# Finale pipeline: the per-batch means are computed one batch ahead, and the self-loop ReLU is placed earlier on ScalarE

A Trainium2 kernel in raw Bass, reviewed for correctness before it was run.

## The reference

~~~python
import numpy as np
import jax
import jax.numpy as jnp
def _softmax(x, axis=-1):
    return jax.nn.softmax(x, axis=axis)
def _gelu(x):
    return jax.nn.gelu(x, approximate=True)
def _silu(x):
    return jax.nn.silu(x)
def _sigmoid(x):
    return jax.nn.sigmoid(x)
def _layernorm(x, axis=-1, eps=1e-05):
    m = jnp.mean(x, axis=axis, keepdims=True)
    v = jnp.var(x, axis=axis, keepdims=True)
    return (x - m) / jnp.sqrt(v + eps)
def _scatter_add(tgt, idx, src, axis=0):
    return tgt.at[idx].add(src)
def _segment_sum(src, seg, n):
    return jax.ops.segment_sum(src, seg, n)
kernel_name = 'mk_gnn_preln_d1_gnn_r8_a548f8'
def setup_inputs(seed: int=0):
    np.random.seed(seed)
    _w = jnp.asarray
    def _rec_inputs():
        import jax
        import jax.numpy as jnp
        _gk = jax.random.key(seed)
        x = -0.0002117 + 1 * jax.random.normal(jax.random.fold_in(_gk, 1), (6250, 256), jnp.float32)
        _s = jax.random.randint(jax.random.fold_in(_gk, 2), (100000,), 0, 6250, jnp.int32)
        _d = jax.random.randint(jax.random.fold_in(_gk, 3), (100000,), 0, 6250, jnp.int32)
        _loop = jnp.arange(6250, dtype=jnp.int32)
        src = jnp.concatenate([_s, _d, _loop])
        dst = jnp.concatenate([_d, _s, _loop])
        _o = jnp.argsort(dst, stable=True)
        src = src[_o]
        dst = dst[_o]
        edge_attr_32 = jax.random.uniform(jax.random.fold_in(_gk, 12), (206250, 32), jnp.float32, 0.0, 1)
        return (x, src, dst, edge_attr_32)
    x, src, dst, edge_attr_32 = _rec_inputs()
    def _L0_gnn_setup():
        import jax, jax.numpy as jnp
        import numpy as np
        N = 12500
        E = 200000
        D_NODE = 256
        D_MSG = 128
        D_RBF = 32
        H = 8
        D_HEAD = D_MSG // H
        key = jax.random.key(seed)
        ks = jax.random.split(key, 12)
        x = jax.random.normal(ks[0], (N, D_NODE), dtype=jnp.float32)
        rbf = jax.random.uniform(ks[1], (E, D_RBF), dtype=jnp.float32)
        dst = jax.random.randint(ks[2], (E,), 0, N)
        r = jax.random.randint(ks[3], (E,), 1, N)
        src = (dst + r) % N
        edge_index = jnp.stack([src, dst]).astype(jnp.int64)
        batch = jnp.zeros((N,), dtype=jnp.int64)
        s = 0.05
        W_n2m = jax.random.normal(ks[4], (D_MSG, D_NODE), dtype=jnp.float32) * s
        W_r2m = jax.random.normal(ks[5], (D_MSG, D_RBF), dtype=jnp.float32) * s
        Wl = jax.random.normal(ks[6], (D_MSG, D_MSG), dtype=jnp.float32) * s
        bl = jnp.zeros((D_MSG,), dtype=jnp.float32)
        Wr = jax.random.normal(ks[7], (D_MSG, D_MSG), dtype=jnp.float32) * s
        br = jnp.zeros((D_MSG,), dtype=jnp.float32)
        We = jax.random.normal(ks[8], (D_MSG, D_MSG), dtype=jnp.float32) * s
        att = jax.random.normal(ks[9], (H, D_HEAD), dtype=jnp.float32) * s
        bias = jnp.zeros((D_MSG,), dtype=jnp.float32)
        W_m2n = jax.random.normal(ks[10], (D_NODE, D_MSG), dtype=jnp.float32) * s
        return {'x': x, 'rbf': rbf, 'edge_index': edge_index, 'batch': batch, 'W_n2m': W_n2m, 'W_r2m': W_r2m, 'Wl': Wl, 'bl': bl, 'Wr': Wr, 'br': br, 'We': We, 'att': att, 'bias': bias, 'W_m2n': W_m2n}
    _L0_gnn_all = _L0_gnn_setup()
    _L0_gnn_in = {k: v for k, v in _L0_gnn_all.items() if k in ('W_n2m', 'W_r2m', 'Wl', 'bl', 'Wr', 'br', 'We', 'att', 'bias', 'W_m2n')}
    del _L0_gnn_all
    return {'x': x, 'src': src, 'dst': dst, 'edge_attr_32': edge_attr_32, 'L0_gnn_W_n2m': _L0_gnn_in['W_n2m'], 'L0_gnn_W_r2m': _L0_gnn_in['W_r2m'], 'L0_gnn_Wl': _L0_gnn_in['Wl'], 'L0_gnn_bl': _L0_gnn_in['bl'], 'L0_gnn_Wr': _L0_gnn_in['Wr'], 'L0_gnn_br': _L0_gnn_in['br'], 'L0_gnn_We': _L0_gnn_in['We'], 'L0_gnn_att': _L0_gnn_in['att'], 'L0_gnn_bias': _L0_gnn_in['bias'], 'L0_gnn_W_m2n': _L0_gnn_in['W_m2n']}
def reference(x, src, dst, edge_attr_32, L0_gnn_W_n2m, L0_gnn_W_r2m, L0_gnn_Wl, L0_gnn_bl, L0_gnn_Wr, L0_gnn_br, L0_gnn_We, L0_gnn_att, L0_gnn_bias, L0_gnn_W_m2n):
    import jax
    import jax.numpy as jnp
    def _L0_gnn_ref(x, rbf, edge_index, batch, W_n2m, W_r2m, Wl, bl, Wr, br, We, att, bias, W_m2n):
        import jax, jax.numpy as jnp
        import numpy as np
        N = 12500
        E = 200000
        D_NODE = 256
        D_MSG = 128
        D_RBF = 32
        H = 8
        D_HEAD = D_MSG // H
        n = x.shape[0]
        h, d = att.shape
        xm = x @ W_n2m.T
        ea = rbf @ W_r2m.T
        src, dst = (edge_index[0], edge_index[1])
        deg = jax.ops.segment_sum(jnp.ones((ea.shape[0],), ea.dtype), dst, num_segments=n)
        loop_attr = jax.ops.segment_sum(ea, dst, num_segments=n) / jnp.maximum(deg, 1.0)[:, None]
        loop_idx = jnp.arange(n, dtype=src.dtype)
        src_f = jnp.concatenate([src, loop_idx])
        dst_f = jnp.concatenate([dst, loop_idx])
        ea_f = jnp.concatenate([ea, loop_attr], axis=0)
        xl = (xm @ Wl.T + bl).reshape(n, h, d)
        xr = (xm @ Wr.T + br).reshape(n, h, d)
        e = (ea_f @ We.T).reshape(-1, h, d)
        u = jax.nn.leaky_relu(xl[src_f] + xr[dst_f] + e, 0.2)
        logits = jnp.einsum('ehd,hd->eh', u, att)
        mx = jax.ops.segment_max(logits, dst_f, num_segments=n)
        p = jnp.exp(logits - mx[dst_f])
        denom = jax.ops.segment_sum(p, dst_f, num_segments=n)
        alpha = p / denom[dst_f]
        msg = xl[src_f] * alpha[:, :, None]
        out = jax.ops.segment_sum(msg, dst_f, num_segments=n).reshape(n, h * d) + bias
        return out @ W_m2n.T
    edge_index = jnp.stack([src, dst])
    batch0 = jnp.zeros((6250,), jnp.int32)
    h = jnp.maximum(_layernorm(x, axis=-1), 0.0)
    x = x + _L0_gnn_ref(h, edge_attr_32, edge_index, batch0, L0_gnn_W_n2m, L0_gnn_W_r2m, L0_gnn_Wl, L0_gnn_bl, L0_gnn_Wr, L0_gnn_br, L0_gnn_We, L0_gnn_att, L0_gnn_bias, L0_gnn_W_m2n)
    return x
_drawn_inputs = setup_inputs
def setup_inputs(seed=0):
    import zlib
    import numpy as np
    out = dict(_drawn_inputs(seed))
    spreads = {'L0_gnn_bl': (0.0, 0.1), 'L0_gnn_br': (0.0, 0.8), 'L0_gnn_bias': (0.0, 0.1)}
    factors = {'edge_attr_32': 8.0,
     'L0_gnn_W_r2m': 8.0,
     'L0_gnn_Wr': 8.0,
     'L0_gnn_We': 8.0,
     'L0_gnn_att': 8.0}
    for name, (base, spread) in spreads.items():
        noise = np.random.default_rng([zlib.crc32(name.encode()), seed]).standard_normal(out[name].shape)
        drawn = base * np.exp(spread * noise) if base else spread * noise
        out[name] = jnp.asarray(drawn.astype(out[name].dtype))
    for name, factor in factors.items():
        out[name] = (out[name] * factor).astype(out[name].dtype)
    return out
~~~

## The kernel before

This version passed the check below.

Parts that the change does not touch are left out, as marked.

~~~python
from contextlib import ExitStack
import numpy as np
import concourse.bass as bass
from concourse import mybir
FP32, BF16, I32 = mybir.dt.float32, mybir.dt.bfloat16, mybir.dt.int32
ALU, ACT, AX = mybir.AluOpType, mybir.ActivationFunctionType, mybir.AxisListType
P = 128
N, D_NODE, D_MSG, D_RBF, HEADS = 6250, 256, 128, 32, 8
D_HEAD = D_MSG // HEADS
E = 206250
TILES = 4
GROUP = TILES * P
SPLIT = 2
PIECE = GROUP // SPLIT
PT = TILES // SPLIT
PIECES = -(-E // PIECE)
OVERLAP = PIECES * PIECE - E
WINDOWS = -(-N // P)
LAST_ROWS = N - (WINDOWS - 1) * P
STEPS = -(-(PIECES + WINDOWS - 1) // SPLIT)
PARTS = 3
HC = D_HEAD + 2
MSG = HEADS * HC
CNT = MSG + 1
AGG = CNT + D_RBF
BIG = 2.0 ** 100
FAR = -2.0 ** 99
NO_NODE = 1 << 20
NO_ROW = WINDOWS * P
EPS = 1e-5
SLOPE = 0.2
RING = 24
SRING = 8
MRING = 3
UNROLL = 48
BATCH = 8
BATCHES = -(-STEPS // BATCH)
MASK_ROWS = BATCHES * BATCH
WALK = SPLIT * MASK_ROWS
META_ROWS = WALK - (WINDOWS - 1)
CHUNKS = -(-MASK_ROWS // P)
LAG = BATCH + 9
ROWS = BATCH * HEADS
SEQ = 2 * SPLIT * BATCH + 1
MASK = PIECE + 1
FIRST = MASK
LAST = FIRST + PIECE
MASKS = LAST + PIECE + 3
XCHUNKS = 6
WRING = 4
FB = 7
FBATCH = WINDOWS // FB
assert FB * FBATCH == WINDOWS
def sweep(eng, start, lo, hi, end, ring, unroll):
    rounds = (hi - lo) // unroll
# ... lines 56 to 64 left out
def one(k):
    return slice(k, k + 1) if isinstance(k, int) else bass.DynSlice(k, 1)
def entries(nc, engine, tab, k, top):
    at_k = slice(SPLIT * k, SPLIT * k + SPLIT) if isinstance(k, int) else bass.DynSlice(SPLIT * k, SPLIT)
    _, values = nc.values_load_multi_w_load_instructions(
        tab[0:1, at_k], engines=[engine], min_val=0, max_val=top,
        skip_runtime_bounds_check_because="the prologue counts the walk's windows and edges within these bounds")
    return values
# ... lines 73 to 82 left out
def gat_kernel(nc, x, src, dst, edge_attr, W_n2m, W_r2m, Wl, bl, Wr, br, We, att, bias, W_m2n, out):
    xl_table = nc.dram_tensor("xl_table", (WINDOWS * P + 1, D_MSG), FP32, kind="Internal").ap()
    meta_dram = nc.dram_tensor("meta_dram", (META_ROWS, 3, PIECE), I32, kind="Internal").ap()
    slot_dram = nc.dram_tensor("slot_dram", (MASK_ROWS, GROUP), BF16, kind="Internal").ap()
    masks_dram = nc.dram_tensor("masks_dram", (WALK, MASKS), BF16, kind="Internal").ap()
    with ExitStack() as ctx:
        def sb(name, shape, dt=FP32):
            return ctx.enter_context(nc.sbuf_tensor(name, shape, dt))
# ... lines 91 to 106 left out
        banks = ctx.enter_context(nc.psum_tensor("banks", [P, 8, 512], FP32))
# ... lines 108 to 116 left out
def prologue(nc, banks, xl_table, meta_dram, slot_dram, masks_dram, inputs,
# ... lines 118 to 124 left out
    with ExitStack() as ctx:
        def sb(name, shape, dt=FP32):
            return ctx.enter_context(nc.sbuf_tensor(name, shape, dt))
        def sem(name):
            return ctx.enter_context(nc.semaphore(name))
# ... lines 130 to 300 left out
        def _(act):
# ... lines 302 to 338 left out
            for w, s, _ in sweep(act, -2, WRING, WINDOWS - 2, WINDOWS, WRING, WRING):
                if inside(w + 2, WINDOWS):
                    if inside(w, WINDOWS):
                        act.wait_ge(hT_done, w + 1)
                    nc.scalar.activation(h[:, s % 2], at(x_sb, w + 2), ACT.Relu, bias=shift[:, one(w + 2)],
                                         scale=rstd[:, one(w + 2)]).then_inc(h_ready, 1)
                if inside(w + 1, WINDOWS):
                    act.wait_ge(hT_done, w + 2)
# ... lines 347 to 415 left out
        def _(dve):
# ... lines 417 to 453 left out
            dve.wait_ge(col_ready, 2)
            nc.vector.tensor_tensor(piece_col[:], entry_col[:], win_col[:], ALU.subtract).then_inc(piece_ready, 2)
            nc.vector.tensor_scalar(plus_base[:], win_col[:], float(P), None, ALU.mult).then_inc(base_ready, 1)
            nc.vector.tensor_scalar(minus_base[:], win_col[:], -float(P), None, ALU.mult).then_inc(base_ready, 1)
# ... lines 458 to 461 left out
            nc.vector.tensor_copy(win_tab[:], walk[0:1, 0]).then_inc(tabs_ready, 1)
            nc.vector.tensor_tensor(walk[0:1, 1], iota_s[0:1, :], walk[0:1, 0], ALU.subtract).then_inc(walk_done, 1)
            dve.wait_ge(walk_done, 3)
            nc.vector.tensor_scalar(edge_tab[:], walk[0:1, 1], float(PIECE), float(E - PIECE), ALU.mult, ALU.min
# ... lines 466 to 483 left out
            def masks_of(to, of, n):
# ... lines 485 to 489 left out
                dve.wait_ge(runs_ready, n)
                nc.vector.tensor_scalar(start, start, -BIG, None, ALU.mult).then_inc(starts_ready, 1)
                dve.wait_ge(starts_ready, n)
                inner, back = start[:, 1:PIECE], start[:, PIECE - 1:0:-1]
# ... lines 494 to 531 left out
            for w, s, r in sweep(dve, 0, WRING, WINDOWS - 2, WINDOWS + 2, WRING, WRING):
# ... lines 533 to 539 left out
                if inside(w - 1, WINDOWS):
                    dve.wait_ge(hi_ready, w)
                    nc.vector.tensor_tensor(rest[:, (s - 1) % WRING], lr_sb[:, (s - 1) % WRING, D_MSG:],
                                            parts_of(xr_parts, w - 1, 0), ALU.subtract).then_inc(rest_ready, 1)
                if inside(w - 2, WINDOWS):
                    dve.wait_ge(mid_ready, w - 1)
                    nc.vector.tensor_tensor(parts_of(xr_parts, w - 2, 2), rest[:, (s - 2) % WRING],
                                            parts_of(xr_parts, w - 2, 1), ALU.subtract).then_inc(lo_ready, 1)
def edge_loop(nc, banks, xl_table, slot_dram, masks_dram, edge_attr,
              xr_parts, ident, ident16, ones, iota_n, node_of, att_pad, Wc2, minus_slot, src_tab, win_tab, edge_tab,
              acc):
    with ExitStack() as ctx:
        def sb(name, shape, dt=FP32):
            return ctx.enter_context(nc.sbuf_tensor(name, shape, dt))
        def sem(name):
            return ctx.enter_context(nc.semaphore(name))
# ... lines 556 to 592 left out
        FULL, GATHERED = SPLIT * 16, TILES * 16
# ... lines 594 to 603 left out
        SET_UP, ACC_PARTS = 4, 7
        TICK, Z = 3, 5
        first, last_turn = -2, STEPS + LAG + 1
        looped = (4 * BATCH - 1, STEPS - 2)
        FORTH, BACK, ENDS, CHAIN, SPREAD, RAISE, TURN, SCALE, RESCALE = 1, 2, 3, 4, 5, 6, 7, 8, 9
# ... lines 609 to 617 left out
        def _(sp):
            for k, s, r in sweep(sp, 0, 4 * BATCH, STEPS, MASK_ROWS, UNROLL, UNROLL):
                if inside(k, STEPS):
# ... lines 621 to 626 left out
                    if inside(k - SRING, STEPS):
                        sp.wait_ge(ohT_ready, k - SRING + 1)
                    sp.dma_start(slot_bc[:, s % SRING], slot_dram[one(k)].broadcast_to([P, GROUP])
                                 ).then_inc(slots_in[s % SRING], 16)
                b, at_m = r * (UNROLL // BATCH) + s // BATCH, s // BATCH % MRING
                if s % BATCH == 0 and inside(b - MRING, BATCHES):
                    sp.wait_ge(last_ready, b - MRING + 1)
                for h in range(SPLIT):
                    at_row = h * ROWS + s % BATCH * HEADS
                    sp.dma_start(masks[at_row:at_row + HEADS, at_m],
                                 masks_dram[one(SPLIT * k + h)].broadcast_to([HEADS, MASKS])).then_inc(masks_in[at_m], 16)
        @block.gpsimd
        def _(pool):
# ... lines 640 to 740 left out
        def _(act):
            for k, s, r in sweep(act, first, *looped, last_turn, UNROLL, UNROLL):
# ... lines 743 to 747 left out
                if has(b):
                    act.wait_ge(spread_done, b + 1)
                    if inside(b - 1, BATCHES):
                        act.wait_ge(node_saved, 2 * b)
                        node = last_node[:, ((s - SCALE) // BATCH - 2) % 3]
                        nc.scalar.activation(factor[:], factor_ps, ACT.Identity, bias=node[:, 1:2], scale=node[:, 0:1]
                                             ).then_inc(factor_ready, 1)
                    else:
                        nc.scalar.activation(factor[:], factor_ps, ACT.Copy).then_inc(factor_ready, 1)
                m = s - LAG + 1
                if inside(k - LAG + 1, STEPS):
# ... lines 759 to 764 left out
                    if inside(k - LAG - 1, STEPS):
                        act.wait_ge(agg_done, TICK * (k - LAG))
                    nc.scalar.activation(onehot[:, m % 2], distance[:], ACT.Relu, scale=-1.0, bias=1.0
                                         ).then_inc(oh_ready, TICK)
                if inside(k, STEPS):
                    for h in range(SPLIT):
                        act.wait_ge(z_done, Z * k + (2, Z)[h])
                        if inside(k - 1, STEPS):
                            act.wait_ge(u_ready, Z * (k - 1) + (2, Z)[h])
                        nc.scalar.activation(relu[:, h], z_ps[h], ACT.Relu, scale=1.0 - SLOPE).then_inc(relu_ready, 2 + h)
                if inside(k + 1, STEPS):
                    act.wait_ge(rbfT_done, k + 2)
# ... lines 777 to 794 left out
        def _(dve):
            nc.vector.memset(msg[:, :, :, MSG:CNT], 1.0).then_inc(set_up, 1)
            nc.vector.memset(seq_max[:], -BIG).then_inc(set_up, 1)
            nc.vector.memset(seq_cut[:], -BIG).then_inc(set_up, 1)
            nc.vector.memset(seq_in[:], -BIG).then_inc(set_up, 1)
            dve.wait_ge(set_up, SET_UP)
            for k, s, r in sweep(dve, first, *looped, last_turn, UNROLL, UNROLL):
# ... lines 802 to 808 left out
                    if inside(k - 2, STEPS):
                        dve.wait_ge(z_done, Z * (k - 1))
                    if (s + 2) % BATCH == 3:
                        b = r * (UNROLL // BATCH) + (s + 2) // BATCH
                        if inside(b - 1, BATCHES):
                            dve.wait_ge(node_saved, 2 * b)
                    nc.vector.tensor_scalar(onehotT[:, n], slot_bc[:, q], node_of[:], None, ALU.is_equal
                                            ).then_inc(ohT_ready, 1)
                    if (s + 2) % BATCH == BATCH - 1:
                        b = r * (UNROLL // BATCH) + (s + 2) // BATCH
                        dve.wait_ge(ohT_ready, k + 3)
                        if inside(b - 3, BATCHES):
                            dve.wait_ge(factor_ready, b - 1)
                        node, column = last_node[:, (s + 2) // BATCH % 3], onehotT[:, n, GROUP - 1:GROUP]
                        nc.vector.tensor_copy(node[:, 0:1], column).then_inc(node_saved, 1)
                        nc.vector.tensor_scalar(node[:, 1:2], column, -1.0, 1.0, ALU.mult, ALU.add
                                                ).then_inc(node_saved, 1)
                if inside(a, STEPS):
                    w_sum = entries(nc, mybir.EngineType.DVE, win_tab, a, WINDOWS - 1)
                if inside(a, STEPS):
                    if isinstance(a, int) and a == 0:
                        dve.wait_ge(acc_zero, ACC_PARTS)
                    if (s - LAG - 1) % BATCH == 0:
                        b = r * (UNROLL // BATCH) + (s - LAG - 1) // BATCH
                        if inside(b - 1, BATCHES):
                            dve.wait_ge(rescaled, b)
                    for h in range(SPLIT):
                        dve.wait_ge(agg_done, TICK * a + (1, TICK)[h])
                        if inside(a - 1, STEPS) or h:
                            dve.wait_ge(added, TICK * a + h)
                        nc.vector.tensor_tensor(at(acc, w_sum[h]), at(acc, w_sum[h]), U_ps[h], ALU.add
                                                ).then_inc(added, 1 + h)
                m = s - LAG + 1
                if inside(k - LAG + 1, STEPS):
                    row = slice(m % BATCH * HEADS, (m % BATCH + 1) * HEADS)
                    if m % BATCH == 0:
                        b = r * (UNROLL // BATCH) + (s - LAG + 1) // BATCH
                        dve.wait_ge(wT_done, b + 1)
                    if inside(k - LAG - 1, STEPS):
                        dve.wait_ge(agg_done, TICK * (k - LAG))
                    to = msg[:, m % 2, :, 0:MSG].rearrange("p t (h c) -> p t h c", c=HC)
                    nc.vector.tensor_tensor(to[:, :, :, 0:D_HEAD],
                                            xl_g[:, m % RING].rearrange("p t (h d) -> p t h d", d=D_HEAD),
                                            w_ps[:, :, row].unsqueeze(3).broadcast_to([P, TILES, HEADS, D_HEAD]),
                                            ALU.mult).then_inc(msg_ready, TICK - 1)
                    nc.vector.tensor_copy(to[:, :, :, D_HEAD:HC], wm_ps[:, :, row]).then_inc(msg_ready, 1)
                if inside(k, STEPS):
                    for h in range(SPLIT):
                        dve.wait_ge(relu_ready, Z * k + (2, Z)[h])
                        if h == 0 and inside(k - 2, STEPS):
                            dve.wait_ge(L_done, k - 1)
                        nc.vector.scalar_tensor_tensor(out=uT[:, s % 2, h * PIECE:(h + 1) * PIECE], in0=z_ps[h],
                                                       scalar=SLOPE, in1=relu[:, h], op0=ALU.mult, op1=ALU.add
                                                       ).then_inc(u_ready, 2 + h)
                b = batch_at(s, r, FORTH)
                if has(b):
                    par, at_m = (s - FORTH) // BATCH % 2 ^ 1, ((s - FORTH) // BATCH - 1) % MRING
                    rounds = r * (UNROLL // BATCH // MRING) + ((s - FORTH) // BATCH - 1) // MRING + 1
                    dve.wait_ge(L_done, min(b * BATCH + BATCH, STEPS) if isinstance(b, int) else b * BATCH + BATCH)
                    dve.wait_ge(masks_in[at_m], rounds * BATCH * SPLIT * 16)
                    nc.vector.tensor_tensor_scan(forth[:], masks[:, at_m, 0:PIECE], LT_ps[par], -BIG, ALU.add, ALU.max
                                                 ).then_inc(forth_done, 1)
                b = batch_at(s, r, BACK)
                if has(b):
                    at_m = ((s - BACK) // BATCH - 1) % MRING
                    dve.wait_ge(forth_done, b + 1)
                    nc.vector.tensor_tensor_scan(run_max[:, ::-1], masks[:, at_m, PIECE:0:-1], forth[:, ::-1], -BIG,
                                                 ALU.add, ALU.max).then_inc(run_done, 1)
                b = batch_at(s, r, CHAIN)
                if has(b):
                    par = (s - CHAIN) // BATCH % 2 ^ 1
                    found, old, new = by_head(seq_in[:]), by_head(seq_max[:, 1 - par]), by_head(seq_max[:, par])
                    nc.vector.tensor_copy(found[:, :, 0:1], old[:, :, SEQ - 1:SEQ]).then_inc(seq_ready, 1)
                    dve.wait_ge(seq_ready, 3 * b + 3)
                    nc.vector.tensor_tensor_scan(seq_forth[:], seq_cut[:, 0:HEADS * SEQ], seq_in[:], -BIG, ALU.add,
                                                 ALU.max).then_inc(seq_half, 1)
                    dve.wait_ge(seq_half, b + 1)
                    nc.vector.tensor_tensor_scan(seq_max[:, par, ::-1], seq_cut[:, HEADS * SEQ:0:-1],
                                                 seq_forth[:, ::-1], -BIG, ALU.add, ALU.max).then_inc(seq_done, 1)
                    dve.wait_ge(seq_done, b + 1)
                    for e in (0, 1):
                        nc.vector.tensor_copy(end_row[:, e].rearrange("o (h k d) -> o d k h", h=SPLIT, k=BATCH),
                                              new[:, :, 1 + e:SEQ:2].rearrange("o d (k h) -> o d k h", h=SPLIT)
                                              ).then_inc(ends_listed, 1)
                    nc.vector.tensor_tensor(fall[:], old[:, :, SEQ - 1], new[:, :, 0], ALU.subtract
                                            ).then_inc(fall_ready, 1)
                b = batch_at(s, r, RAISE)
                if has(b):
                    par, at_m = (s - RAISE) // BATCH % 2 ^ 1, ((s - RAISE) // BATCH - 1) % MRING
                    dve.wait_ge(ends_ready, b + 1)
                    nc.vector.scalar_tensor_tensor(out=forth[:], in0=masks[:, at_m, FIRST:FIRST + PIECE],
                                                   scalar=ends[:, 0:1], in1=run_max[:], op0=ALU.add, op1=ALU.max
                                                   ).then_inc(firsts_raised, 1)
                    dve.wait_ge(firsts_raised, b + 1)
                    nc.vector.scalar_tensor_tensor(out=run_max[:], in0=masks[:, at_m, LAST:LAST + PIECE],
                                                   scalar=ends[:, 1:2], in1=forth[:], op0=ALU.add, op1=ALU.max
                                                   ).then_inc(run_ready, 1)
                    dve.wait_ge(run_ready, b + 1)
                    nc.vector.tensor_tensor(low[:], LT_ps[par], run_max[:], ALU.subtract).then_inc(below_ready, 1)
                    nc.vector.scalar_tensor_tensor(out=last_max[:], in0=masks[:, at_m, 1:MASK], scalar=-1.0 / BIG,
                                                   in1=run_max[:], op0=ALU.mult, op1=ALU.mult).then_inc(last_ready, 1)
                b = batch_at(s, r, RESCALE)
                if has(b) and inside(b - 1, BATCHES):
                    dve.wait_ge(factor_ready, b + 1)
                    dve.wait_ge(added, TICK * (a + 1))
                    last = acc[:, one(w_sum[SPLIT - 1]), 0:MSG].rearrange("p a (h c) -> p (a h) c", c=HC)
                    nc.vector.tensor_tensor(last, last, factor[:].unsqueeze(2).broadcast_to([P, HEADS, HC]), ALU.mult
                                            ).then_inc(rescaled, 1)
def finale(nc, banks, x, xl_table, xr_parts, ident, ident16, att_bc, Wc, W_outT, bias_col, acc, out):
    with ExitStack() as ctx:
        def sb(name, shape, dt=FP32):
            return ctx.enter_context(nc.sbuf_tensor(name, shape, dt))
        def sem(name):
            return ctx.enter_context(nc.semaphore(name))
        x_in = sb("x_in", [P, 2, FB, D_NODE])
        xl_in = sb("xl_in", [P, 2, FB, D_MSG])
        deg = sb("deg", [P, FB])
        inv_deg = sb("inv_deg", [P, FB])
        mean = sb("mean", [P, FB, D_RBF])
        meanT = sb("meanT", [P, FB, P])
        missing = sb("missing", [P, FB])
        node_max = sb("node_max", [P, FB, HEADS])
        z = sb("z_loop", [P, FB, D_MSG])
        relu_z = sb("relu_z", [P, FB, D_MSG])
        u = sb("u_loop", [P, FB, D_MSG])
        u_att = sb("u_att_loop", [P, FB, D_MSG])
        loop_logit = sb("loop_logit", [P, FB, HEADS])
        top = sb("top", [P, FB, HEADS])
        falls = sb("falls", [P, 2, FB, HEADS])
        weights = sb("weights", [P, 2, FB, HEADS])
        total_old = sb("total_old", [P, FB, HEADS])
        total = sb("total", [P, FB, HEADS])
        inv_total = sb("inv_total", [P, FB, HEADS])
        shares = sb("shares", [P, 2, FB, HEADS])
        old = sb("old", [P, 2, FB, D_MSG])
        own = sb("own", [P, 2, FB, D_MSG])
        gatT = sb("gatT", [P, FB, P])
        result = sb("result", [P, 2, FB, D_NODE])
        (deg_done, missing_done, inv_done, node_max_done, mean_done, meanT_done, meanT_ready, z_done, z_added, relu_done,
         u_done, att_done, logit_done, top_done, falls_done, weights_done, told_done, total_done, itotal_done,
         shares_done, old_done, own_done, gatT_done, gatT_ready, y_done, result_ready, tail_loaded, meanT_zero) = map(sem, (
             "deg_done", "missing_done", "inv_done", "node_max_done", "mean_done", "meanT_done", "meanT_ready",
             "zl_done", "z_added", "relul_done", "ul_done", "attl_done", "logitl_done", "top_done", "falls_done", "weights_done",
             "told_done", "total_done", "itotal_done", "shares_done", "old_done", "own_done", "gatT_done",
             "gatT_ready", "y_done", "result_ready", "tail_loaded", "meanT_zero"))
        xl_loaded, x_loaded = ([sem(f"{name}_loaded{i}") for i in (0, 1)] for name in ("xl", "x"))
        written = [sem(f"written{i}") for i in (0, 1)]
        block = ctx.enter_context(nc.Block())
        T_ps = banks[:, 0:2].rearrange("p b (w d) -> p (b w) d", d=P)
        z_ps = banks[:, 2:4].rearrange("p b (w d) -> p (b w) d", d=D_MSG)
        y_ps = banks[:, 4:8].rearrange("p b (w d) -> p (b w) d", d=D_NODE)
        halves = ((0, 4), (4, FB))
        @block.sync
        def _(sp):
            def rows(table, b, n=FB):
                return table[b * (FB * P):b * (FB * P) + n * P, :].rearrange("(w p) d -> p w d", p=P)
            def load_x(b):
                whole = FB if b < FBATCH - 1 else FB - 1
                sp.dma_start(x_in[:, b % 2, 0:whole], rows(x, b, whole)).then_inc(x_loaded[b % 2], 16)
                if b == FBATCH - 1:
                    sp.dma_start(x_in[0:LAST_ROWS, b % 2, FB - 1], x[N - LAST_ROWS:N, :]).then_inc(tail_loaded, 16)
            for b in (0, 1):
                sp.dma_start(xl_in[:, b], rows(xl_table, b)).then_inc(xl_loaded[b], 16)
            for b in (0, 1):
                load_x(b)
            for b in range(FBATCH):
                if b + 2 < FBATCH:
                    sp.wait_ge(own_done, b + 1)
                    sp.dma_start(xl_in[:, b % 2], rows(xl_table, b + 2)).then_inc(xl_loaded[b % 2], 16)
                sp.wait_ge(result_ready, 2 * (b + 1))
                whole = FB if b < FBATCH - 1 else FB - 1
                sp.dma_start(rows(out, b, whole), result[:, b % 2, 0:whole]).then_inc(written[b % 2], 16)
                if b + 2 < FBATCH:
                    load_x(b + 2)
            sp.dma_start(out[N - LAST_ROWS:N, :], result[0:LAST_ROWS, (FBATCH - 1) % 2, FB - 1]
                         ).then_inc(written[(FBATCH - 1) % 2], 16)
            for i in (0, 1):
                sp.wait_ge(written[i], 16 * (len(range(i, FBATCH, 2)) + (i == (FBATCH - 1) % 2)))
        @block.gpsimd
        def _(pool):
            nc.gpsimd.memset(meanT[:], 0.0).then_inc(meanT_zero, 1)
        @block.tensor
        def _(pe):
            for b in range(-1, FBATCH):
                n = b + 1
                if n < FBATCH:
                    pe.wait_ge(mean_done, n + 1)
                    if b >= 1:
                        pe.wait_ge(gatT_ready, b)
                    for i in range(FB):
                        mm = nc.tensor.transpose(T_ps[0:D_RBF, i], mean[:, i], ident[:])
                    mm.then_inc(meanT_done, 1)
                    if n:
                        pe.wait_ge(z_added, n)
                    for lo, hi in halves:
                        for part in range(PARTS):
                            nc.tensor.matmul(z_ps[:, lo:hi], ident16[:], xr_parts[:, n * FB + lo:n * FB + hi, part],
                                             start=part == 0, stop=False)
                    pe.wait_ge(meanT_ready, n + 1)
                    for i in range(FB):
                        mm = nc.tensor.matmul(z_ps[:, i], meanT[:, i], Wc[:], start=False, stop=i + 1 in (4, FB))
                    mm.then_inc(z_done, 1)
                if b >= 0:
                    pe.wait_ge(old_done, b + 1)
                    pe.wait_ge(own_done, b + 1)
                    pe.wait_ge(meanT_ready, min(n + 1, FBATCH))
                    for i in range(FB):
                        nc.tensor.matmul(T_ps[:, i], old[:, b % 2, i], ident[:], start=True, stop=False)
                        mm = nc.tensor.matmul(T_ps[:, i], own[:, b % 2, i], ident[:], start=False, stop=True)
                    mm.then_inc(gatT_done, 1)
                    pe.wait_ge(gatT_ready, b + 1)
                    if b:
                        pe.wait_ge(result_ready, 2 * b)
                    for lo, hi in halves:
                        for i in range(lo, hi):
                            mm = nc.tensor.matmul(y_ps[:, i], gatT[:, i], W_outT[:], start=True, stop=True)
                        mm.then_inc(y_done, 1)
        @block.scalar
        def _(act):
            for b in range(-1, FBATCH):
                n = b + 1
                if n < FBATCH:
                    act.wait_ge(meanT_done, n + 1)
                    if n == 0:
                        act.wait_ge(meanT_zero, 1)
                    nc.scalar.activation(meanT[0:D_RBF], T_ps[0:D_RBF, 0:FB], ACT.Copy).then_inc(meanT_ready, 1)
                if b >= 0:
                    act.wait_ge(gatT_done, b + 1)
                    if b:
                        act.wait_ge(y_done, 2 * b)
                    nc.scalar.activation(gatT[:], T_ps[:, 0:FB], ACT.Identity, bias=bias_col[:]).then_inc(gatT_ready, 1)
                if n < FBATCH:
                    act.wait_ge(z_added, n + 1)
                    if n:
                        act.wait_ge(u_done, n)
                    nc.scalar.activation(relu_z[:], z[:], ACT.Relu, scale=1.0 - SLOPE).then_inc(relu_done, 1)
                if n < FBATCH:
                    act.wait_ge(falls_done, 2 * n + 2)
                    nc.scalar.activation(weights[:], falls[:], ACT.Exp).then_inc(weights_done, 1)
        @block.vector
        def _(dve):
            def heads(ap):
                return ap.rearrange("p w (h d) -> p w h d", h=HEADS)
            def spread(ap):
                return ap.unsqueeze(3).broadcast_to([P, FB, HEADS, D_HEAD])
            def of(b):
                return acc[:, b * FB:(b + 1) * FB]
            def sums_of(b):
                return of(b)[:, :, 0:MSG].rearrange("p w (h c) -> p w h c", c=HC)
            def means(n):
                if n:
                    dve.wait_ge(meanT_done, n)
                nc.vector.tensor_scalar(deg[:], of(n)[:, :, MSG], 1.0, None, ALU.max).then_inc(deg_done, 1)
                nc.vector.tensor_scalar(missing[:], of(n)[:, :, MSG], 1.0, -1.0, ALU.min, ALU.add
                                        ).then_inc(missing_done, 1)
                dve.wait_ge(deg_done, n + 1)
                nc.vector.reciprocal(inv_deg[:], deg[:]).then_inc(inv_done, 1)
                dve.wait_ge(inv_done, n + 1)
                nc.vector.tensor_tensor(mean[:], of(n)[:, :, CNT:AGG],
                                        inv_deg[:].unsqueeze(2).broadcast_to([P, FB, D_RBF]), ALU.mult
                                        ).then_inc(mean_done, 1)
                dve.wait_ge(missing_done, n + 1)
                nc.vector.scalar_tensor_tensor(
                    out=node_max[:], in0=missing[:].unsqueeze(2).broadcast_to([P, FB, HEADS]), scalar=BIG,
                    in1=sums_of(n)[:, :, :, HC - 1], op0=ALU.mult, op1=ALU.add).then_inc(node_max_done, 1)
            def results(b):
                for half, (lo, hi) in enumerate(halves):
                    dve.wait_ge(y_done, 2 * b + half + 1)
                    if half == 0:
                        dve.wait_ge(x_loaded[b % 2], (b // 2 + 1) * 16)
                        if b >= 2:
                            dve.wait_ge(written[b % 2], (b // 2) * 16)
                    if half and b == FBATCH - 1:
                        dve.wait_ge(tail_loaded, 16)
                    nc.vector.tensor_tensor(result[:, b % 2, lo:hi], y_ps[:, lo:hi], x_in[:, b % 2, lo:hi], ALU.add
                                            ).then_inc(result_ready, 1)
            for b in range(-1, FBATCH):
                n = b + 1
                if n < FBATCH:
                    means(n)
                if b >= 0:
                    dve.wait_ge(weights_done, b + 1)
                    nc.vector.tensor_tensor(total_old[:], sums_of(b)[:, :, :, D_HEAD], weights[:, 0], ALU.mult
                                            ).then_inc(told_done, 1)
                    dve.wait_ge(told_done, b + 1)
                    nc.vector.tensor_tensor(total[:], total_old[:], weights[:, 1], ALU.add).then_inc(total_done, 1)
                    dve.wait_ge(total_done, b + 1)
                    nc.vector.reciprocal(inv_total[:], total[:]).then_inc(itotal_done, 1)
                    dve.wait_ge(itotal_done, b + 1)
                    nc.vector.tensor_tensor(shares[:], weights[:],
                                            inv_total[:].unsqueeze(1).broadcast_to([P, 2, FB, HEADS]), ALU.mult
                                            ).then_inc(shares_done, 1)
                    dve.wait_ge(shares_done, b + 1)
                    if b >= 2:
                        dve.wait_ge(gatT_done, b - 1)
                    nc.vector.tensor_tensor(heads(old[:, b % 2]), sums_of(b)[:, :, :, 0:D_HEAD], spread(shares[:, 0]),
                                            ALU.mult).then_inc(old_done, 1)
                    dve.wait_ge(xl_loaded[b % 2], (b // 2 + 1) * 16)
                    nc.vector.tensor_tensor(heads(own[:, b % 2]), heads(xl_in[:, b % 2]), spread(shares[:, 1]),
                                            ALU.mult).then_inc(own_done, 1)
                if n < FBATCH:
                    dve.wait_ge(z_done, n + 1)
                    dve.wait_ge(xl_loaded[n % 2], (n // 2 + 1) * 16)
                    if n:
                        dve.wait_ge(u_done, n)
                    nc.vector.tensor_tensor(z[:], z_ps[:, 0:FB], xl_in[:, n % 2], ALU.add).then_inc(z_added, 1)
                if b >= 1:
                    results(b - 1)
                if n < FBATCH:
                    dve.wait_ge(relu_done, n + 1)
                    nc.vector.scalar_tensor_tensor(out=u[:], in0=z[:], scalar=SLOPE, in1=relu_z[:],
                                                   op0=ALU.mult, op1=ALU.add).then_inc(u_done, 1)
                    dve.wait_ge(u_done, n + 1)
                    nc.vector.tensor_tensor(u_att[:], u[:], att_bc[:].unsqueeze(1).broadcast_to([P, FB, D_MSG]),
                                            ALU.mult).then_inc(att_done, 1)
                    dve.wait_ge(att_done, n + 1)
                    nc.vector.tensor_reduce(loop_logit[:], heads(u_att[:]), AX.X, ALU.add).then_inc(logit_done, 1)
                    dve.wait_ge(logit_done, n + 1)
                    dve.wait_ge(node_max_done, n + 1)
                    nc.vector.tensor_tensor(top[:], loop_logit[:], node_max[:], ALU.max).then_inc(top_done, 1)
                    dve.wait_ge(top_done, n + 1)
                    nc.vector.tensor_tensor(falls[:, 0], node_max[:], top[:], ALU.subtract
                                            ).then_inc(falls_done, 1)
                    nc.vector.tensor_tensor(falls[:, 1], loop_logit[:], top[:], ALU.subtract).then_inc(falls_done, 1)
            results(FBATCH - 1)
_INS = ["x", "src", "dst", "edge_attr_32"] + ["L0_gnn_" + n for n in (
    "W_n2m", "W_r2m", "Wl", "bl", "Wr", "br", "We", "att", "bias", "W_m2n")]
def kernel(**inputs):
    import concourse.bacc as bacc
    from concourse.bass_utils import run_bass_kernel_spmd as run
    nc = bacc.Bacc("TRN2", target_bir_lowering=False, num_devices=1)
    arrays, args = {}, []
    for name in _INS:
        a = np.ascontiguousarray(inputs[name])
        arrays[f"in_{name}"] = a
        args.append(nc.dram_tensor(f"in_{name}", a.shape, mybir.dt.from_np(a.dtype), kind="ExternalInput").ap())
    args.append(nc.dram_tensor("out_0", (N, D_NODE), FP32, kind="ExternalOutput").ap())
    gat_kernel(nc, *args)
    return run(nc, [arrays], core_ids=[0]).results[0]["out_0"]
~~~

## The change

The finale handles 49 windows in seven batches. The change takes the neighbour-mean work of the next batch out of the head of VectorE's trip and runs it in the gap while ScalarE computes the self-loop ReLU, so that TensorE finds `mean` ready for its transposes. `node_max` gets two slots, because the next batch's maxima are now written before the current batch's are used. On ScalarE the ReLU moves ahead of the `gatT` evacuation, so that VectorE's logit chain does not wait behind it.

~~~diff
--- before.py
+++ after.py
@@ -926,9 +926,9 @@
         inv_deg = sb("inv_deg", [P, FB])
         mean = sb("mean", [P, FB, D_RBF])
         meanT = sb("meanT", [P, FB, P])
         missing = sb("missing", [P, FB])
-        node_max = sb("node_max", [P, FB, HEADS])
+        node_max = sb("node_max", [P, 2, FB, HEADS])
         z = sb("z_loop", [P, FB, D_MSG])
         relu_z = sb("relu_z", [P, FB, D_MSG])
         u = sb("u_loop", [P, FB, D_MSG])
         u_att = sb("u_att_loop", [P, FB, D_MSG])
@@ -1031,18 +1031,18 @@
                     act.wait_ge(meanT_done, n + 1)
                     if n == 0:
                         act.wait_ge(meanT_zero, 1)
                     nc.scalar.activation(meanT[0:D_RBF], T_ps[0:D_RBF, 0:FB], ACT.Copy).then_inc(meanT_ready, 1)
+                if n < FBATCH:
+                    act.wait_ge(z_added, n + 1)
+                    if n:
+                        act.wait_ge(u_done, n)
+                    nc.scalar.activation(relu_z[:], z[:], ACT.Relu, scale=1.0 - SLOPE).then_inc(relu_done, 1)
                 if b >= 0:
                     act.wait_ge(gatT_done, b + 1)
                     if b:
                         act.wait_ge(y_done, 2 * b)
                     nc.scalar.activation(gatT[:], T_ps[:, 0:FB], ACT.Identity, bias=bias_col[:]).then_inc(gatT_ready, 1)
-                if n < FBATCH:
-                    act.wait_ge(z_added, n + 1)
-                    if n:
-                        act.wait_ge(u_done, n)
-                    nc.scalar.activation(relu_z[:], z[:], ACT.Relu, scale=1.0 - SLOPE).then_inc(relu_done, 1)
                 if n < FBATCH:
                     act.wait_ge(falls_done, 2 * n + 2)
                     nc.scalar.activation(weights[:], falls[:], ACT.Exp).then_inc(weights_done, 1)
         @block.vector
@@ -1057,8 +1057,9 @@
                 return of(b)[:, :, 0:MSG].rearrange("p w (h c) -> p w h c", c=HC)
             def means(n):
                 if n:
                     dve.wait_ge(meanT_done, n)
+                    dve.wait_ge(node_max_done, n)
                 nc.vector.tensor_scalar(deg[:], of(n)[:, :, MSG], 1.0, None, ALU.max).then_inc(deg_done, 1)
                 nc.vector.tensor_scalar(missing[:], of(n)[:, :, MSG], 1.0, -1.0, ALU.min, ALU.add
                                         ).then_inc(missing_done, 1)
                 dve.wait_ge(deg_done, n + 1)
@@ -1068,9 +1069,9 @@
                                         inv_deg[:].unsqueeze(2).broadcast_to([P, FB, D_RBF]), ALU.mult
                                         ).then_inc(mean_done, 1)
                 dve.wait_ge(missing_done, n + 1)
                 nc.vector.scalar_tensor_tensor(
-                    out=node_max[:], in0=missing[:].unsqueeze(2).broadcast_to([P, FB, HEADS]), scalar=BIG,
+                    out=node_max[:, n % 2], in0=missing[:].unsqueeze(2).broadcast_to([P, FB, HEADS]), scalar=BIG,
                     in1=sums_of(n)[:, :, :, HC - 1], op0=ALU.mult, op1=ALU.add).then_inc(node_max_done, 1)
             def results(b):
                 for half, (lo, hi) in enumerate(halves):
                     dve.wait_ge(y_done, 2 * b + half + 1)
@@ -1081,12 +1082,11 @@
                     if half and b == FBATCH - 1:
                         dve.wait_ge(tail_loaded, 16)
                     nc.vector.tensor_tensor(result[:, b % 2, lo:hi], y_ps[:, lo:hi], x_in[:, b % 2, lo:hi], ALU.add
                                             ).then_inc(result_ready, 1)
+            means(0)
             for b in range(-1, FBATCH):
                 n = b + 1
-                if n < FBATCH:
-                    means(n)
                 if b >= 0:
                     dve.wait_ge(weights_done, b + 1)
                     nc.vector.tensor_tensor(total_old[:], sums_of(b)[:, :, :, D_HEAD], weights[:, 0], ALU.mult
                                             ).then_inc(told_done, 1)
@@ -1111,8 +1111,10 @@
                     dve.wait_ge(xl_loaded[n % 2], (n // 2 + 1) * 16)
                     if n:
                         dve.wait_ge(u_done, n)
                     nc.vector.tensor_tensor(z[:], z_ps[:, 0:FB], xl_in[:, n % 2], ALU.add).then_inc(z_added, 1)
+                if n + 1 < FBATCH:
+                    means(n + 1)
                 if b >= 1:
                     results(b - 1)
                 if n < FBATCH:
                     dve.wait_ge(relu_done, n + 1)
@@ -1124,11 +1126,11 @@
                     dve.wait_ge(att_done, n + 1)
                     nc.vector.tensor_reduce(loop_logit[:], heads(u_att[:]), AX.X, ALU.add).then_inc(logit_done, 1)
                     dve.wait_ge(logit_done, n + 1)
                     dve.wait_ge(node_max_done, n + 1)
-                    nc.vector.tensor_tensor(top[:], loop_logit[:], node_max[:], ALU.max).then_inc(top_done, 1)
+                    nc.vector.tensor_tensor(top[:], loop_logit[:], node_max[:, n % 2], ALU.max).then_inc(top_done, 1)
                     dve.wait_ge(top_done, n + 1)
-                    nc.vector.tensor_tensor(falls[:, 0], node_max[:], top[:], ALU.subtract
+                    nc.vector.tensor_tensor(falls[:, 0], node_max[:, n % 2], top[:], ALU.subtract
                                             ).then_inc(falls_done, 1)
                     nc.vector.tensor_tensor(falls[:, 1], loop_logit[:], top[:], ALU.subtract).then_inc(falls_done, 1)
             results(FBATCH - 1)
 _INS = ["x", "src", "dst", "edge_attr_32"] + ["L0_gnn_" + n for n in (
~~~

## The check

The check is the build for the chip, then a run in the instruction-level simulator with its race detector on. The run must end, and the outputs must be finite and agree with the reference within bounds. The ways it can end:

A. it passes
B. a data race: two accesses to the same memory (SBUF, PSUM or DRAM) that nothing orders, a PSUM bank conflict among them
C. a semaphore race: a wait that different increments can meet, or an increment or clear that is not ordered with a wait and can change what the wait sees
D. deadlock or hang: instructions wait on each other for ever, whether the build finds the cycle, the simulator stops, or the run times out
E. NaN or inf turns up in an output or on the way
F. wrong values: finite, but they differ from the reference by more than the check allows
G. a read of memory that was never written or still holds another tile's data, or an access out of bounds
H. the build refuses the kernel: no space, an operand or instruction that the hardware rules do not allow, or a check of the builder such as low-precision accumulation
I. the chip stops the program with an error

## The review, before the run

All changed code is in `finale`, which is shown whole. FBATCH is 7, and the loops run b = -1..6 with n = b+1.

**`node_max` slots (the place that deserves least trust).**
- `means(n + 1)` writes slot (n+1)%2 in trip b. The last readers of that slot are `top` and `falls[:, 0]` of batch n-1, issued in the previous trip.
- Trip b opens with `dve.wait_ge(weights_done, b + 1)`, which is n. ScalarE gives that count only after `falls_done` reaches 2n, so both `falls` of batch n-1, and `top` before them, have completed.
- At b = -1, `means(1)` writes slot 1, which nobody has read. At b = 0, `means(2)` writes slot 0 after `weights_done` >= 1.
- Both reads use `n % 2`, and the write uses its own argument's parity.
- `top` waits for `node_max_done` >= n+1. The count may already be n+2, but one in-order engine makes every increment, and `means(n+1)` has already waited for n+1.

**Single-slot temporaries of `means(m)`.**
- `missing`: its reader is the previous `node_max` op. Formerly the wait before `top` covered this; `top` now comes later, and the new `dve.wait_ge(node_max_done, n)` covers it.
- `deg`: its reader, the reciprocal, was covered by the `inv_done` wait of the previous call.
- `inv_deg`: read by the previous `mean` op. `meanT_done` >= m implies that TensorE saw `mean_done` >= m.
- `mean`: TensorE's transposes of batch m-1 read it, and `meanT_done` >= m follows them.

**Call count.** `means(0)` precedes the loop, and `means(n + 1)` runs for n = 0..5. That is seven calls, matching TensorE's waits `mean_done` 1..7. The run-ahead cannot pass one batch, because `means(n+1)` needs `meanT_done` n+1.

**Deadlock, trip b.**
- VectorE: the old/own part needs `weights_done` n, from ScalarE's previous trip.
- VectorE's z needs `z_done` n+1. TensorE gives it from `mean_done` n+1 (previous VectorE trip), `gatT_ready` b (previous ScalarE trip), `z_added` n and `meanT_ready` n+1.
- `means(n+1)` needs `meanT_done` n+1, which TensorE posts before `z_done` n+1, so that wait is already met.
- `results(b-1)` needs `y_done` 2b from TensorE's previous trip. That needs `gatT_ready` b and `result_ready` 2(b-1), the latter from VectorE's previous trip.
- ScalarE's moved ReLU needs `z_added` n+1 and `u_done` n. Neither depends on this trip's `gatT`. Before `z_added`, VectorE needs only `gatT_done` b-1, two trips old.
- `gatT` needs `gatT_done` b+1 and `y_done` 2b. TensorE reaches the former after `z_done`, `old_done`, `own_done` and `meanT_ready`, all independent of the ReLU's place.
- Trip 6 has no n part. `results(5)` brings `result_ready` to 12, TensorE writes the last y, and `results(6)` follows. No cycle appears.

**PSUM.**
- T_ps (banks 0-1): the transposes wait for `gatT_ready` b from b = 1. At b = 0, TensorE has already waited for `meanT_ready` 1. The earlier `mean_done` exposes no unread data.
- The `gatT` matmuls still wait for `meanT_ready`.
- z_ps (banks 2-3) is guarded by `z_added`.
- y_ps halves occupy banks 4-5 and 6-7, so a read of the first half does not meet writes of the second. `result_ready` 2b guards reuse.

**Other buffers.**
- `relu_z`: overwritten only after `u_done` n.
- `z`: overwritten after `u_done` n, and u itself waited for the ReLU.
- `meanT`: ScalarE's previous ReLU waited for `z_added` n, hence for the matmuls that read `meanT`.
- `weights` and `falls`: their guards are unchanged.
- `xl_in`: reloaded after `own_done`, and the z that reads the same slot comes earlier on VectorE with its completion observed.
- `x_in` and `result`: their waits are untouched.

**Space, shapes, numerics.** `node_max` grows by 224 bytes per partition. The finale's own tiles come to roughly 76 KiB, with `acc` and `xr_parts` about 71 KiB more, against about 208 KiB usable on the Trainium skill's "SBUF — State Buffer" page. The other persistent tensors are not all visible, but the margin is wide. Each slot is written in full before it is read. The arithmetic is the same, in the same order for each value.

A 96%, B 1%, C 0.5%, D 1%, E 0.2%, F 0.5%, G 0.3%, H 0.4%, I 0.1%.

Forecast: A

## The result

The version passed the check. It also gave the right result on a Trainium2 chip.

## An earlier try

An earlier version of this change failed with a data race:

~~~text
RaceCondition: Single-core race (core 0)
WRITE(missing) without proper synchronization with prior op READ(missing) which is DVE instruction #4165, but this WRITE is only synchronized with DVE instructions through #4164.
Prior Instruction I-26325 : DVE TensorScalarPtr wait:S[missing_done]>=1 out=[dt.float32@node_max_set:[[112, 128], [1, 56]]] in=[dt.float32@missing_set:[[7, 128], [1, 7], [0, 8]], 1267650600228229400000000000000, dt.float32@acc_set+17:[[8673, 128], [177, 7], [18, 8]]] op0=AluOpType.mult reverse0=False op1=AluOpType.add reverse1=False apply_transpose=False is_tensor_scalar_addr=False is_scalar_tensor_tensor=True is_tensor_tensor_scan=False negate_second_output=False  update:S[node_max_done]++1
Current Instruction I-26331 : DVE TensorScalarPtr out=[dt.float32@missing_set:[[7, 128], [1, 7]]] in=[dt.float32@acc_set+1383:[[8673, 128], [177, 7]], 1, -1] op0=AluOpType.min reverse0=False op1=AluOpType.add reverse1=False apply_transpose=False is_tensor_scalar_addr=False is_scalar_tensor_tensor=False is_tensor_tensor_scan=False negate_second_output=False  update:S[missing_done]++1
~~~

From that version to this one:

~~~diff
--- before.py
+++ after.py
@@ -1052,18 +1052,19 @@
             def spread(ap):
                 return ap.unsqueeze(3).broadcast_to([P, FB, HEADS, D_HEAD])
             def of(b):
                 return acc[:, b * FB:(b + 1) * FB]
             def sums_of(b):
                 return of(b)[:, :, 0:MSG].rearrange("p w (h c) -> p w h c", c=HC)
             def means(n):
                 if n:
                     dve.wait_ge(meanT_done, n)
+                    dve.wait_ge(node_max_done, n)
                 nc.vector.tensor_scalar(deg[:], of(n)[:, :, MSG], 1.0, None, ALU.max).then_inc(deg_done, 1)
                 nc.vector.tensor_scalar(missing[:], of(n)[:, :, MSG], 1.0, -1.0, ALU.min, ALU.add
                                         ).then_inc(missing_done, 1)
                 dve.wait_ge(deg_done, n + 1)
                 nc.vector.reciprocal(inv_deg[:], deg[:]).then_inc(inv_done, 1)
                 dve.wait_ge(inv_done, n + 1)
                 nc.vector.tensor_tensor(mean[:], of(n)[:, :, CNT:AGG],
                                         inv_deg[:].unsqueeze(2).broadcast_to([P, FB, D_RBF]), ALU.mult
                                         ).then_inc(mean_done, 1)
~~~

## Which parts matter

Each of these was run through the same check:

- the change without its part at lines 1035 to 1035 (from `if b >= 0:`) of the kernel before: deadlocked ("DeadlockException: Deadlock detected! / simulate(): machine quiescent with 41 timeline(s) still parked — deadlock: /   core 0 I-25862: parked on SemWait { wait: SyncWait { sync_type: semaphore, id: 139, ant_name: Some("own_done"), wait_mode: sem_ge_imm, wait_value: Some(1), wait_reg: None }, receive_overhead_ns: 0 }")
- the change without its part at lines 1040 to 1061 (from `if n < FBATCH:`) of the kernel before: failed with a data race ("RaceCondition: Single-core race (core 0) / WRITE(missing) without proper synchronization with prior op READ(missing) which is DVE instruction #4165, but this WRITE is only synchronized with DVE instructions through #4164. / Prior Instruction I-26345 : DVE TensorScalarPtr wait:S[missing_done]>=1 out=[dt.float32@node_max_set:[[112, 128], [1, 56]]] in=[dt.float32@missing_set:[[7, 128], [1, 7], [0, 8]], 1267650600228229400000000000000, dt.float32@acc_set+17:[[8673, 128], [177, 7], [18, 8]]] op0=AluOpType.mult reverse0=False op1=AluOpType.add reverse1=False a")
- the change without its part at lines 1115 to 1130 (from `if b >= 1:`) of the kernel before: was refused by the build ("AssertionError: tensor_tensor free size mismatch: AP[0] has 56 elements per partition, AP[2] has 112 elements per partition /   line 1146, in kernel: gat_kernel(nc, *args) /   line 116, in gat_kernel: finale(nc, banks, x, xl_table, xr_parts, ident, ident16, att_bc, Wc, W_outT, bias_col, acc, out)")

## Why

**The reuse of `missing`.** This is the place where the earlier try failed, and that try decides it. The two versions differ only by `dve.wait_ge(node_max_done, n)` inside `means`. Without it the check reported a race on `missing`.

The reported offsets name the batches. `acc_set+17` is batch 0, and `acc_set+1383` is 7·177 + 144, which is batch 1. So the read is the `node_max` op of `means(0)`, and the write is `missing` in `means(1)`, in trip b = -1.

Of the waits between the two, `xl_loaded` comes from a DMA that does not depend on VectorE, and `z_done` and `meanT_done` go back through TensorE to `mean_done`. The code issues `mean` just before `node_max`. This fits the message, which says the write is synchronized through #4164 while the read is #4165. Program order on VectorE did not count as order.

The kernel before had the needed wait. `dve.wait_ge(node_max_done, n + 1)` stood before `top`, and the next `means` came a trip later. The change puts the next `means` ahead of that wait, so the guard has to be repeated.

The run without the part at lines 1040 to 1061 shows the same race. That part also holds the deletion of the old ReLU block, so the earlier try is the cleaner evidence.

**The other temporaries.** `deg` is covered by the previous call's `dve.wait_ge(inv_done, n + 1)`. `inv_deg` is covered by `dve.wait_ge(meanT_done, n)`, since TensorE posts that only after it has seen `mean_done`. The same wait covers `mean`, which the transposes read.

**`node_max` slots.** `means(n + 1)` writes slot (n+1)%2, last read by `top` and `falls[:, 0]` of batch n-1. The trip opens with `dve.wait_ge(weights_done, b + 1)`, that is n, and ScalarE gives that only after `falls_done` reaches 2n.

With a single slot, batch n+1 would overwrite the maxima before `top` of batch n, by code order. That was not run. Leaving out lines 1115 to 1130, which also hold the early `means(n + 1)` call, stopped at the build, because `top` then read all of `node_max`, 112 elements against 56. That shows only that the reads must carry the slot index.

**The moved ReLU.** In code order VectorE issues `z` before it waits for `relu_done`. ScalarE's ReLU waits for `z_added` n+1 and `u_done` n. TensorE posts `z_done` before its wait for `old_done`, and `z` needs no `gatT` of the same trip. So the ReLU can stand before `gatT` without a cycle.

The run without the insertion at line 1035 still keeps the deletion of the old block, so it has no ReLU at all. VectorE then stops in trip b = -1 at `dve.wait_ge(relu_done, n + 1)`, which precedes trip 0's `own`. By code order the parked `own_done` wait is SP's in its b = 0 trip, because TensorE would stop earlier. It is a missing increment, and says nothing of the order of ReLU and `gatT`.

**Counts.** `means(0)` and six calls for n = 0..5 make seven, which meets `mean_done` 1..7 on TensorE.

**Not settled.** No run had the ReLU in its old place alone together with the early `means`, and none combined the early `means` with one `node_max` slot and matching reads. No timing is shown, so whether the change saves time is open.

## On a chip

A simulator pass does not itself show that an engine order sound in the model holds under the chip's own timing; here the version also gave the right result on a Trainium2 chip. The Trainium skill's "VectorE: DVE Perf Modes" page supports keeping the same-engine semaphores, since it measured stale reads of a value the preceding Vector operation had just written, without one. The pair on `missing` is a write after a read, which that page does not report measuring. Nothing shown gives the speed on the chip.

## The review in hindsight

The forecast was right. The step that decided it is the one on `missing`: "Formerly the wait before `top` covered this; `top` now comes later, and the new `dve.wait_ge(node_max_done, n)` covers it." The earlier try failed on exactly that pair when the line was absent.

The review named the `node_max` slots as the place of least trust and took `missing` after them. The runs show that the wait guarding `missing` was needed; no run tested the guard of the `node_max` slots.

One figure has the wrong unit: the finale's tiles come to 75,572 bytes, about 74 KiB, not 76 KiB. The conclusion on space is unaffected.

The ReLU and deadlock steps agree with the passing run.

## What to carry to other kernels

When a block of work is moved ahead of other code on the same engine, list every buffer the block reuses, and find for each the wait that used to order its last reader before the new write. A wait that now comes after the block no longer protects it, and the check did not accept program order on the engine in its place. Check single-slot temporaries as well as the buffer that was given a second slot. When a buffer gains a slot dimension, check the slot index of every read and write of it.
